# A change to a kernel

A Trainium2 kernel in raw Bass. Each change is traced through the code before it is run; then its result is given, and at the end why.

## The inputs

From the reference program:

~~~python
kernel_name = 'mk_gnn_resnorm_d4_gnn_r32_523c3a'
~~~

The reference program's inputs, by name, type and shape:

~~~text
x: float32 [3125, 128]
src: int32 [53125]
dst: int32 [53125]
edge_attr_128: float32 [53125, 128]
edge_type_2: int32 [53125]
edge_type_9: int32 [53125]
L0_gnn_memory: float32 [1, 128]
L0_gnn_gru_w_ih: float32 [384, 128]
L0_gnn_gru_w_hh: float32 [384, 128]
L0_gnn_gru_b_ih: float32 [384]
L0_gnn_gru_b_hh: float32 [384]
L0_gnn_wt_w: float32 [16384, 128]
L0_gnn_wt_b: float32 [16384]
L0_gnn_lin_b: float32 [128]
L1_gnn_W_data: float32 [128, 128]
L1_gnn_b_data: float32 [128]
L1_gnn_W_control: float32 [128, 128]
L1_gnn_b_control: float32 [128]
L1_gnn_W_self: float32 [128, 128]
L1_gnn_b_self: float32 [128]
L2_gnn_question_emb: float32 [1, 128]
L3_gnn_W_msg: float32 [128, 128]
L3_gnn_b_msg: float32 [128]
L3_gnn_edge_embed: float32 [9, 128]
L3_gnn_W_ih: float32 [384, 128]
L3_gnn_W_hh: float32 [384, 128]
L3_gnn_b_ih: float32 [384]
L3_gnn_b_hh: float32 [384]
~~~

## The kernel

This version passes the check below. Parts that the changes do not touch are left out, as marked.

~~~python
from contextlib import ExitStack
import concourse.bass as bass
from concourse import mybir
ALU = mybir.AluOpType
ACT = mybir.ActivationFunctionType
F32 = mybir.dt.float32
BF16 = mybir.dt.bfloat16
I32 = mybir.dt.int32
AXX = mybir.AxisListType.X
D = 128
N = 3125
E = 53125
B = 125
NB = N // B
G = 5
GB = NB // G
GW = GB * B
HALF = (313, 312)
T = E // B
CT = 25
NCH = T // CT
PIECE = GB * GW
ROW = 3136
NPIECE = G * G
W3 = 3
WIN = [(25 * c + 13) // 17 for c in range(NCH)]
KEYS = W3 * NB
SLOTS = NB * NB + NB
LANES = 128
KC = 4
RING = 4
OHR = 5
CAP_CUT = 0
ELEMS = NPIECE * 128 * ROW
F = 12
FN = F + 1
EPS = 1e-5
MAGIC = 12582912.0
FAR = 16777216.0
class Steps:
    def __init__(self, eng, sem):
        self.eng, self.sem, self.n = eng, sem, 0
    def __call__(self, ins):
        self.n += 1
        ins.then_inc(self.sem, 1)
        self.eng.wait_ge(self.sem, self.n)
def program(nc, x, src, dst, attr, ty2, ty9, mem, wih0, bih0, bhh0, wt, wtb, linb,
            wd, bd, wc, bc, ws, bs, quest, wmsg, bmsg, embed, wih, whh, bih, bhh, out):
    with ExitStack() as ctx:
        def sb(name, shape, dt=F32):
            return ctx.enter_context(nc.sbuf_tensor(name, shape, dt))
        def pb(name):
            return ctx.enter_context(nc.psum_tensor(name, [128, 512], F32))
        def sem(name):
            return ctx.enter_context(nc.semaphore(name))
        COUNT, CTRL, SIM = 0, 1, 2
        dts = [BF16, BF16, F32]
        dense = [nc.dram_tensor(n, [ELEMS + 128, 1], dt, kind="Internal").ap()
                 for n, dt in zip(("count_all", "count_ctrl", "sim_sum"), dts)]
        over = [nc.dram_tensor(n, [ELEMS + 128, 1], F32, kind="Internal").ap() for n in ("over_all", "over_ctrl")]
        def pieces(a):
            return a[0:ELEMS, :].rearrange("(q p n) o -> q p (n o)", p=128, n=ROW)
# ... lines 63 to 65 left out
        buckets = [nc.dram_tensor(f"bucket{k}", [LANES * SLOTS, 2], F32, kind="Internal").ap() for k in range(KC)]
        ring = sb("ring", [128, RING, 3200])
        xa = sb("xa", [128, NB, D])
        xb = sb("xb", [128, NB, D])
        xc = sb("xc", [128, NB, D])
        xT = sb("xT", [D, N])
# ... lines 72 to 75 left out
        work = sb("work", [128, GB * GW + 64])
        def part(at, shape, dt=F32, lanes=B):
            n = 1
            for d in shape:
                n *= d
            words = n if dt == F32 else (n + 1) // 2
            a = work[0:lanes, at:at + words]
            if dt != F32:
                a = a.bitcast(dt)[:, 0:n]
            if len(shape) == 2:
                a = a.rearrange("p (a b) -> p a b", b=shape[1])
            return a
# ... lines 88 to 96 left out
        norm2 = sb("norm2", [B, 2, CT])
        normr = sb("normr", [B, 2, CT])
        dots = sb("dots", [B, 2, CT])
        iot_i = sb("iot_i", [128, 129], I32)
        iot = sb("iot", [128, 129])
        ident = sb("ident", [128, 128])
        tri = sb("tri", [128, 128])
        before = sb("before", [B, B], BF16)
        ones_bf = sb("ones_bf", [128, 128], BF16)
        iota_bf = sb("iota_bf", [128, 128], BF16)
        zrow = sb("zrow", [128, 512], BF16)
        q_bc = sb("q_bc", [B, D])
        q_n = sb("q_n", [B, D])
# ... lines 110 to 117 left out
        r_t = part(2940, [8, CT])
        nov = sb("nov", [128, 4])
        nov_i = sb("nov_i", [1, 1], I32)
        fb = sb("fb", [128, 6, 30])
        kb = sb("kb", [B, B])
        kcol = sb("kcol", [B, 4])
        v3 = sb("v3", [B, 3])
# ... lines 125 to 161 left out
        row_s = ring[:, 1, 0:GB * GW].rearrange("p (r n) -> p r n", r=GB)
        back = ring[:, 2:4, :].rearrange("p a n -> p (a n)")
        bk = back[:, 0:KC * SLOTS * 2].rearrange("p (k s e) -> p k s e", k=KC, e=2)
        ohs = back[:, 5504:5504 + OHR * 64].bitcast(BF16).rearrange("p (o n) -> p o n", o=OHR)
        ohd = back[:, 3904:3904 + 1600].bitcast(BF16)[:, 0:OHR * 5 * B].rearrange("p (o m n) -> p o m n", o=OHR, m=5)
        featc = back.bitcast(BF16)[:, 0:SLOTS * F].rearrange("p (s f) -> p s f", f=F)
        fields = xs3[1][:, :, :, :].rearrange("p a b d -> p (a b d)").bitcast(F32)
        fld = fields[:, 0:6 * SLOTS].rearrange("p (n s) -> p n s", s=SLOTS)
        zero = fields[:, 0:2 * SLOTS]
        bank_sets = [ctx.enter_context(nc.psum_tensor(f"banks{i}", [128, 3, 512], F32)) for i in range(2)]
        acc = [bank_sets[0][:, 0, :], bank_sets[0][:, 1, :]]
        dn = [bank_sets[0][:, 2, :], bank_sets[1][:, 0, :]]
        tp = [bank_sets[1][:, 1, :], bank_sets[1][:, 2, :]]
        cnt = pb("cnt")
        gx = pb("gx")
        sets = [[acc[0], acc[1], dn[0]], [dn[1], tp[0], tp[1]]]
        names = """ld_edges ld_x ld_w ld_q zeroed iota_done consts prod_done square_done sums_done norm_in norm_out
            attr_in0 attr_in1 oh_ready table_ps0 table_ps1 ps_free slots_ready prefilled bucket_in
            nov_in nov_ps nov_ready fields_ready row_init oh_full oh_used group_ps evac rows_ready built
            tile_ready keyrow same_ready tile_sums idx_ready tile_done over_zero over_zero_b over_in over_used fbv
            cnt_init counts_psum counts_sb countsT_ps countsT_sb q_ssq q_norm q_ready
            gi gru_ready0 gru_rz gru_t gru_n u_ready wt_in0 wt_in1 wt_used nw_ready w_small
# ... lines 184 to 186 left out
        S = {n: sem(n) for n in names}
# ... lines 188 to 196 left out
        PASSES = [(COUNT, xs3[0]), (COUNT, xs3[1]), (CTRL, xs3[1]), (SIM, xc), (SIM, xa), (COUNT, xs3[0])]
        CPASS = {L0: 0, L1A: 1, L1B: 2, L3: 3}
        block = ctx.enter_context(nc.Block())
        def piece_loop(eng, body):
            with eng.Fori(0, G - 1) as a:
                body(6 * a, True, 155 * a)
                with eng.Fori(0, G) as b:
                    body(6 * a + b + 1, False, 155 * a + 25 * b + 30)
            body(24, True, 620)
        def tiles_of(r, diagonal):
            return [[5 * r + c] + ([25 + r] if diagonal and c == r else []) for c in range(GB)]
        def row_order(r, diagonal):
            n, at = sum(len(t) for q in range(r) for t in tiles_of(q, diagonal)), []
            for c, t in enumerate(tiles_of(r, diagonal)):
                at.append([(n + i, col) for i, col in enumerate(t)])
                n += len(t)
            return at
        @block.sync
        def _(sp):
            for n, a in enumerate((dst, src, ty2, ty9)):
# ... lines 217 to 222 left out
            for c in range(NCH):
# ... lines 224 to 226 left out
                for lo, hi in ((0, 112), (112, B)):
                    sp.dma_start(attr_buf[c % 2][lo:hi], attr_v[c, lo:hi]).then_inc(S[f"attr_in{c % 2}"], 16)
                if c == 1:
                    sp.dma_start(xa[0:B, :, :], x.rearrange("(b p) d -> p b d", p=B)).then_inc(S["ld_x"], 16)
            sp.wait_ge(S["sums_done"], NCH)
            for k in range(KC):
                sp.wait_ge(scat[k], 16 * len(range(k, T, KC)))
                sp.dma_start(bk[:, k, :, :], buckets[k].rearrange("(p s) e -> p s e", p=LANES)).then_inc(S["bucket_in"], 16)
            def rows(piece, diagonal, _):
                for r in range(GB):
                    sp.wait_ge(S["rows_ready"], 4 * (GB * piece + r + 1) + 4)
                    for m in range(2):
                        sp.dma_start(dense_v[m][bass.ds(piece, 1), :, r * GW:(r + 1) * GW].rearrange("a p n -> (a p) n"),
                                     row_c[:, r, m, :]).then_inc(row_out[r], 16)
                    sp.dma_start(dense_v[SIM][bass.ds(piece, 1), :, r * GW:(r + 1) * GW].rearrange("a p n -> (a p) n"),
                                 row_s[:, r, :]).then_inc(row_out[r], 16)
            piece_loop(sp, rows)
            for r in range(GB):
                sp.wait_ge(row_out[r], 48 * (NPIECE + 1))
            sp.sem_inc(S["built"], 1)
            sp.wait_ge(S["nov_ready"], 1)
            over_n = sp.value_load(nov_i[0:1, 0:1], min_val=0, max_val=E)
            with sp.If(over_n > 0):
# ... lines 250 to 256 left out
            for n, (m, _) in enumerate(PASSES):
                for g in range(G):
                    if m != SIM:
                        with sp.If(over_n > 0):
                            for s in range(NB):
                                at = (CPASS[n] * G + g) * NB + s
                                if at:
                                    sp.wait_ge(S["over_used"], at)
                                k, r = divmod(s, GB)
                                sp.dma_start(obuf[:, :], over_v[m][g * G + k][:, r * GW:(r + 1) * GW]).then_inc(S["over_in"], 16)
                    for k in range(G):
                        at = (n * G + g) * G + k
                        if at >= RING:
                            sp.wait_ge(S["piece_used"], at - RING + 1)
                        elif at == 2:
                            sp.wait_ge(S["counts_psum"], 1)
                        to = ring[:, at % RING, 0:PIECE] if m == SIM else ring[:, at % RING, 0:ROW // 2].bitcast(BF16)[:, 0:PIECE]
                        sp.dma_start(to, dense_v[m][g * G + k][:, 0:PIECE]).then_inc(piece_in[at % RING], 16)
            out_v = out.rearrange("(b p) d -> p b d", p=B)
            for g in range(G):
                sp.wait_ge(S["x_ready"], 3 * G + g + 1)
                sp.dma_start(out_v[:, g * GB:(g + 1) * GB, :], xa[0:B, g * GB:(g + 1) * GB, :]).then_inc(S["out_done"], 16)
            sp.wait_ge(S["out_done"], 16 * G)
        @block.gpsimd
        def _(pool):
            nc.gpsimd.iota(iot_i[:, 0:128], pattern=[[1, 128]], base=0, channel_multiplier=0).then_inc(S["iota_done"], 1)
            nc.gpsimd.iota(iot_i[:, 128:129], pattern=[[1, 1]], base=0, channel_multiplier=1).then_inc(S["iota_done"], 1)
            nc.gpsimd.memset(zero, 0.0).then_inc(S["zeroed"], 1)
            pool.wait_ge(S["prefilled"], 16 * KC)
            for t in range(T):
                if t % CT == 0:
                    pool.wait_ge(S["slots_ready"], t // CT + 1)
                if t >= KC:
                    pool.wait_ge(scat[t % KC], 16 * (t // KC))
                nc.gpsimd.indirect_dma_start(
                    buckets[t % KC], bass.IndirectOffsetOnAxis(ap=slot[:, t:t + 1], axis=0), rec[:, t, :], None,
                    bounds_check=LANES * SLOTS - 1, oob_is_err=False).then_inc(scat[t % KC], 16)
            pool.wait_ge(S["nov_ready"], 1)
            over_n = pool.value_load(nov_i[0:1, 0:1], min_val=0, max_val=E)
            with pool.If(over_n > 0):
                pool.wait_ge(S["built"], 1)
                nc.gpsimd.memset(obuf[:, :], 0.0).then_inc(S["over_zero"], 1)
                pool.wait_ge(S["over_zero_b"], 16 * 2 * NPIECE * GB)
                nc.gpsimd.memset(mark[:, :], 0.0).then_inc(S["tile_done"], 1)
                last_elem = pool.to_reg(ELEMS + 127)
                with pool.Fori(0, T) as t:
                    pool.wait_ge(S["idx_ready"], t + 1)
                    nc.gpsimd.tensor_tensor(mark[:, :], kcol[0:1, 0:1], kcol[0:1, 0:1], ALU.add)\
                        .then_inc(S["tile_done"], 1)
                    for m in range(3):
                        nc.gpsimd.indirect_dma_start(
                            over_dst[m], bass.IndirectOffsetOnAxis(ap=idx[:, 0:1], axis=0), s3[:, m:m + 1], None,
                            bounds_check=last_elem, oob_is_err=True, compute_op=ALU.add).then_inc(oscat[m], 16)
        @block.scalar
        def _(act):
# ... lines 312 to 328 left out
            for c in range(NCH + 1):
# ... lines 330 to 338 left out
                if c >= 1:
                    act.wait_ge(S["norm_in"], c)
                    nc.scalar.activation(normr[:, (c - 1) % 2, :], norm2[:, (c - 1) % 2, :], ACT.Sqrt).then_inc(S["norm_out"], 1)
            act.wait_ge(S["row_init"], 2)
            for r in range(GB):
                act.sem_inc(row_out[r], 48)
            act.sem_inc(S["rows_ready"], 4)
            def evacuate(piece, diagonal, _):
                for r in range(GB):
                    act.wait_ge(row_out[r], 48 * (piece + 1))
                    for h, (lo, hi) in enumerate(((0, 3), (3, 5))):
                        act.wait_ge(S["group_ps"], 10 * piece + 2 * r + h + 1)
                        ps = bank_sets[h][0:B, 0:hi - lo, :]
                        nc.scalar.copy(row_c[0:B, r, :, lo * B:hi * B].rearrange("p m (c n) -> p c m n", n=B),
                                       ps[:, :, 0:2 * B].rearrange("p c (m n) -> p c m n", m=2)).then_inc(S["rows_ready"], 1)
                        nc.scalar.copy(row_s[0:B, r, lo * B:hi * B].rearrange("p (c n) -> p c n", n=B),
                                       ps[:, :, 2 * B:3 * B]).then_inc(S["rows_ready"], 1)
            piece_loop(act, evacuate)
            for b in range(NB):
                act.wait_ge(S["countsT_ps"], b + 1)
                nc.scalar.copy(countsT[:, b * B:(b + 1) * B], tp[b % 2][0:FN, 0:B]).then_inc(S["countsT_sb"], 1)
            def transposed(turn):
                for c in range(7):
                    act.wait_ge(S["t_ready"], turn * 7 + c + 1)
                    lo, hi = c * 4, min(NB, c * 4 + 4)
                    nc.scalar.copy(xT[:, lo * B:hi * B], tp[c % 2][:, 0:(hi - lo) * B]).then_inc(S["t_free"], 1)
            USED = {L0: 0, L1B: G, L2A: 2 * G, L2B: 3 * G, L3: 4 * G}
            def group_out(n, g, to):
                act.wait_ge(S["piece_used"], G * (n * G + g + 1))
                if n != L1A and USED[n] + g > 0:
                    act.wait_ge(S["agg_used"], USED[n] + g)
                for h in range(2):
                    nc.scalar.copy(to[:, h * HALF[0]:h * HALF[0] + HALF[h]], acc[h][:, 0:HALF[h]]).then_inc(S["acc_free"], 1)
            def norm_part(k):
                act.wait_ge(S["xc_ready"], k + 1)
                nc.scalar.activation(sq[:, :, :], yc[:, :, :], ACT.Square).then_inc(S["sq_ready"], 1)
                act.wait_ge(S["sd_in"], k + 1)
                nc.scalar.activation(st[:, 2, :], st[:, 1, :], ACT.Sqrt, bias=epsc[0:B, 0:1], scale=1.0 / D).then_inc(S["sd_ready"], 1)
# ... lines 377 to 392 left out
            for g in range(G):
                group_out(L3, g, agg)
                for h in range(2):
                    w, lo = HALF[h], h * HALF[0]
                    act.wait_ge(S["msg_ready"], 2 * g + h + 1)
                    nc.scalar.copy(mT[:, lo:lo + w], dn[h][:, 0:w]).then_inc(S["m_ready"], 1)
                    act.wait_ge(S["gates_ready"], 2 * g + h + 1)
                    for k in range(2):
                        nc.scalar.activation(gr[:, k, lo:lo + w], tp[k][:, 0:w], ACT.Sigmoid, bias=b3s[:, k:k + 1]).then_inc(S["rz_ready"], 1)
                    act.wait_ge(S["n_in"], 2 * g + h + 1)
                    nc.scalar.activation(gr[:, 2, lo:lo + w], gr[:, 3, lo:lo + w], ACT.Tanh, bias=b3[:, 0, 2:3]).then_inc(S["n_ready"], 1)
                act.wait_ge(S["yt_ready"], g + 1)
                nc.scalar.copy(y[:, 0:4, :], dn[0][0:B, :].rearrange("p (b d) -> p b d", d=D)).then_inc(S["y_ready"], 1)
                nc.scalar.copy(y[:, 4, :], dn[1][0:B, 0:D]).then_inc(S["y_ready"], 1)
                norm_part(3 * G + g)
        @block.tensor
        def _(pe):
            pe.sem_inc(S["oh_used"], OHR)
            pe.wait_ge(S["ld_w"], 16 * 19)
            for k in range(3):
                last = nc.tensor.matmul(gx[:, k:k + 1], wih0_s[:, k * D:(k + 1) * D], mem_c[:, :], start=True, stop=True)
            last.then_inc(S["gi"], 1)
            pe.wait_ge(S["consts"], 1)
            for c in range(NCH):
                pe.wait_ge(S["oh_ready"], c + 1)
                for m, w in ((0, before[:, :]), (1, ones_bf[0:B, 0:B])):
                    for j in range(CT):
                        last = nc.tensor.matmul(acc[m][0:B, 0:KEYS], w, oh[:, j, :], start=(j == 0), stop=(j == CT - 1))
                    last.then_inc(S["table_ps0"], 1)
                if c == 0:
                    pe.wait_ge(S["u_ready"], 1)
                if c < 16:
                    pe.wait_ge(S[f"wt_in{c % 2}"], 16 * (c // 2 + 1))
                    for o in range(8):
                        last = nc.tensor.matmul(dn[1][:, c * 8 + o:c * 8 + o + 1], wtr[:, c % 2, o * D:(o + 1) * D], gru[:, 5:6],
                                                start=True, stop=True)
                    last.then_inc(S["wt_used"], 1)
            pe.wait_ge(S["nov_in"], 1)
            nc.tensor.matmul(gx[0:1, 8:9], nov[0:B, 0:1], nov[0:B, 1:2], start=True, stop=True).then_inc(S["nov_ps"], 1)
            nc.tensor.matmul(cnt[0:B, 0:NB * F], zrow[0:B, 0:B], zrow[0:B, 0:NB * F], start=True, stop=False,
                             skip_group_check=True).then_inc(S["cnt_init"], 1)
            pe.wait_ge(S["cnt_init"], 1)
            pe.wait_ge(S["nw_ready"], 1)
            def blocks(piece, diagonal, before_n):
                db0 = (piece * 13) // 64 * GB if isinstance(piece, int) else ((piece * 13) >> 6) * GB
                for r in range(GB):
                    for c, tiles in enumerate(row_order(r, diagonal)):
                        h = c // 3
                        ps = sets[h][c - 3 * h]
                        if c % 3 == 0:
                            pe.wait_ge(S["rows_ready"], 20 * piece + 4 * r + 2 * h + 2)
                        for i, (n, col) in enumerate(tiles):
                            o = n % OHR
                            pe.wait_ge(S["oh_full"], before_n + n + 1)
                            end = i == len(tiles) - 1
                            nc.tensor.matmul(ps[0:B, 0:3 * B], ohs[:, o, 0:B], ohd[:, o, 0:3, :].rearrange("p m n -> p (m n)"),
                                             start=(i == 0), stop=False, skip_group_check=True)
                            nc.tensor.matmul(ps[0:B, 2 * B:3 * B], ohs[:, o, 0:B], ohd[:, o, 3, :], start=False, stop=False,
                                             skip_group_check=True)
                            last = nc.tensor.matmul(ps[0:B, 2 * B:3 * B], ohs[:, o, 0:B], ohd[:, o, 4, :], start=False, stop=end,
                                                    skip_group_check=True)
                            if end and c in (2, 4):
                                last.then_inc(S["group_ps"], 1)
                            src_col = 25 * piece + col if col < 25 else 625 + db0 + (col - 25)
                            last = nc.tensor.matmul(cnt[0:B, bass.ds((db0 + c) * F, F)], ohd[:, o, 0, :],
                                                    featc[:, bass.ds(src_col, 1), :].rearrange("p a f -> p (a f)"),
                                                    start=False, stop=False, skip_group_check=True)
                            last.then_inc(S["oh_used"], 1)
            piece_loop(pe, blocks)
            pe.wait_ge(S["nov_ready"], 1)
            over_n = pe.value_load(nov_i[0:1, 0:1], min_val=0, max_val=E)
            with pe.If(over_n > 0):
                with pe.Fori(0, T) as t:
                    pe.wait_ge(S["tile_ready"], t + 1)
                    nc.tensor.transpose(tp[0][0:B, 0:B], kb[:, :], ident[0:B, 0:B]).then_inc(S["keyrow"], 1)
                    nc.tensor.matmul(cnt[0:B, 0:NB * F], ohoff[:, :], rhs12[:, :, :].rearrange("p b f -> p (b f)"),
                                     start=False, stop=False, skip_group_check=True)
                    pe.wait_ge(S["same_ready"], t + 1)
                    nc.tensor.matmul(tp[1][0:B, 0:3], same[:, :], v3[:, :], start=True, stop=True).then_inc(S["tile_sums"], 1)
            nc.tensor.matmul(cnt[0:B, 0:NB * F], zrow[0:B, 0:B], zrow[0:B, 0:NB * F], start=False, stop=True,
                             skip_group_check=True).then_inc(S["counts_psum"], 1)
            pe.wait_ge(S["rows_ready"], 20 * NPIECE + 4)
            pe.wait_ge(S["counts_sb"], 1)
            for b in range(NB):
                if b >= 2:
                    pe.wait_ge(S["countsT_sb"], b - 1)
                nc.tensor.transpose(tp[b % 2][0:FN, 0:B], counts[:, b, :], ident[0:B, 0:B]).then_inc(S["countsT_ps"], 1)
            pe.wait_ge(S["countsT_sb"], NB)
            def transposes(turn, xs):
                for c in range(7):
                    if turn * 7 + c >= 2:
                        pe.wait_ge(S["t_free"], turn * 7 + c - 1)
                    for b in range(c * 4, min(NB, c * 4 + 4)):
                        last = nc.tensor.transpose(tp[c % 2][:, (b % 4) * B:(b % 4 + 1) * B], xs[0:B, b, :], ident[0:B, 0:B])
                    last.then_inc(S["t_ready"], 1)
# ... lines 488 to 520 left out
            def linear(k, g, terms, bias):
                pe.wait_ge(S["h_ready"], k * G + g + 1)
                if k * G + g >= 1:
                    pe.wait_ge(S["lin_free"], k * G + g)
                for b in range(GB):
                    o = dn[b // 4][0:B, (b % 4) * D:(b % 4 + 1) * D]
                    for i, (lhs, base, w) in enumerate(terms):
                        nc.tensor.matmul(o, lhs[:, (base + b) * B:(base + b + 1) * B], w, start=(i == 0), stop=False)
                    last = nc.tensor.matmul(o, countsT[:, (g * GB + b) * B:(g * GB + b + 1) * B], bias, start=False, stop=True)
                last.then_inc(S["lin_ready"], 1)
# ... lines 531 to 557 left out
            for g in range(G):
# ... lines 559 to 567 left out
                for h in range(2):
# ... lines 569 to 579 left out
                    nc.tensor.matmul(gx[:, 0:w], wih_s[:, 2 * D:3 * D], m, start=True, stop=True)
                    nc.tensor.matmul(cnt[:, 0:w], whh_s[:, 2 * D:3 * D], hh, start=True, stop=True).then_inc(S["gates_ready"], 1)
                pe.wait_ge(S["yT_ready"], 2 * (g + 1))
                for b in range(GB):
                    last = nc.tensor.transpose(dn[b // 4][0:B, (b % 4) * D:(b % 4 + 1) * D], hT[:, b * B:(b + 1) * B], ident[:, :])
                last.then_inc(S["yt_ready"], 1)
        @block.vector
        def _(dve):
# ... lines 588 to 597 left out
            step(v.memset(nov[:, :], 1.0))
            dve.wait_ge(S["iota_done"], 2)
            step(v.tensor_copy(iot[:, :], iot_i[:, :]))
            step(v.tensor_copy(iota_bf[:, :], iot_i[:, 0:128]))
            lane = iot[:, 128:129]
            step(v.tensor_scalar(ident[:, :], iot[:, 0:128], lane, None, ALU.is_equal))
            step(v.tensor_scalar(before[:, :], iot[0:B, 0:B], lane[0:B], None, ALU.is_gt))
            step(v.tensor_tensor(earlier[:, :, :], iot[0:B, 0:CT].unsqueeze(1).to_broadcast([B, CT, CT]),
                                 iot[0:B, 0:CT].unsqueeze(2).to_broadcast([B, CT, CT]), ALU.is_lt))
            v.tensor_scalar(tri[:, :], iot[:, 0:128], lane, None, ALU.is_lt).then_inc(S["consts"], 1)
            dve.wait_ge(S["ld_q"], 16)
            step(v.tensor_tensor(q_n[:, :], q_bc[:, :], q_bc[:, :], ALU.mult))
# ... lines 610 to 630 left out
            def floor_div(o, i, by, t, mul=1.0, plus=0.0):
                step(v.tensor_scalar(t, i, mul / by, (plus + 0.5) / by - 0.5, ALU.mult, ALU.add))
                step(v.tensor_scalar(o, t, MAGIC, -MAGIC, ALU.add, ALU.add))
# ... lines 634 to 675 left out
            def one_hot_rows(c):
                v.tensor_tensor(oh[:, :, :], iot[0:B, 0:KEYS].unsqueeze(1).to_broadcast([B, CT, KEYS]),
                                key_c[:, c, :].unsqueeze(2).to_broadcast([B, CT, KEYS]), ALU.is_equal).then_inc(S["oh_ready"], 1)
# ... lines 679 to 712 left out
            v.tensor_copy(nov[0:B, 1:2], ones_bf[0:B, 0:1]).then_inc(S["nov_in"], 1)
            dve.wait_ge(S["nov_ps"], 1)
            v.tensor_copy(nov_i[:, :], gx[0:1, 8:9]).then_inc(S["nov_ready"], 1)
            dve.wait_ge(S["wt_used"], 16)
            v.tensor_tensor(nwT[:, :], dn[1][:, 0:D], wtb_s[:, :], ALU.add).then_inc(S["nw_ready"], 1)
            def split(i, xs, g):
                blk = slice(g * GB, (g + 1) * GB)
                hi, mid, lo = (xs3[i][0:B, n, blk, :] for n in range(3))
                step(v.tensor_copy(hi, xs[0:B, blk, :]))
                step(v.tensor_tensor(sp_t, xs[0:B, blk, :], hi, ALU.subtract))
                step(v.tensor_copy(mid, sp_t))
                v.tensor_tensor(lo, sp_t, mid, ALU.subtract).then_inc(S["split_ready"], 1)
                split_n[0] += 1
                dve.wait_ge(S["split_ready"], split_n[0])
# ... lines 727 to 733 left out
            S_row = v.memset(row_s.rearrange("p r n -> p (r n)"), 0.0)
            S_row.then_inc(S["row_init"], 2)
            dve.wait_ge(S["bucket_in"], 16 * KC)
            dve.wait_ge(S["prefilled"], 16 * KC)
            so_f, do_f, t1_f, hi_f, mid_f, lo_f = (fld[:, n, :] for n in range(6))
            w = [work[:, n * SLOTS:(n + 1) * SLOTS] for n in range(4)]
            step(v.tensor_tensor(w[0], bk[:, 0, :, 0], bk[:, 1, :, 0], ALU.add))
            step(v.tensor_tensor(w[1], bk[:, 0, :, 1], bk[:, 1, :, 1], ALU.add))
            for k in range(2, KC):
                step(v.tensor_tensor(w[0], w[0], bk[:, k, :, 0], ALU.add))
                step(v.tensor_tensor(w[1], w[1], bk[:, k, :, 1], ALU.add))
            rnd = back[:, 3904:3904 + SLOTS // 2].bitcast(BF16)
            step(v.tensor_copy(rnd, w[1]))
            step(v.tensor_copy(hi_f, rnd))
            step(v.tensor_tensor(w[2], w[1], hi_f, ALU.subtract))
            step(v.tensor_copy(rnd, w[2]))
            step(v.tensor_copy(mid_f, rnd))
            step(v.tensor_tensor(lo_f, w[2], mid_f, ALU.subtract))
            step(v.tensor_scalar(t1_f, w[0], 262144.0, None, ALU.is_ge))
            step(v.scalar_tensor_tensor(w[0], t1_f, -262144.0, w[0], ALU.mult, ALU.add))
            floor_div(w[3], w[0], 16384.0, w[1])
            step(v.scalar_tensor_tensor(w[0], w[3], -16384.0, w[0], ALU.mult, ALU.add))
            floor_div(w[2], w[0], 128.0, w[1])
            step(v.scalar_tensor_tensor(w[0], w[2], -128.0, w[0], ALU.mult, ALU.add))
            step(v.tensor_scalar(so_f, w[0], 1.0, None, ALU.subtract))
            step(v.tensor_scalar(do_f, w[2], 1.0, None, ALU.subtract))
            step(v.tensor_scalar(featc[:, :, 0], t1_f, 0.0, None, ALU.is_equal))
            step(v.tensor_copy(featc[:, :, 1], t1_f))
            step(v.memset(featc[:, :, 2], 1.0))
            step(v.tensor_tensor(featc[:, :, 3:12], w[3].unsqueeze(2).to_broadcast([128, SLOTS, 9]),
                                 iot[:, 0:9].unsqueeze(1).to_broadcast([128, SLOTS, 9]), ALU.is_equal))
            def one_hots(piece, diagonal, before_n):
                v.tensor_scalar(fb[:, :, 0:25], fld[:, :, bass.ds(25 * piece, 25)], 1.0, None, ALU.mult).then_inc(S["fields_ready"], 1)
                if diagonal:
                    g5 = 20 if isinstance(piece, int) else piece // 6 * 5
                    v.tensor_scalar(fb[:, :, 25:30], fld[:, :, bass.ds(625 + g5, GB)], 1.0, None, ALU.mult).then_inc(S["fields_ready"], 1)
                    dve.wait_ge(S["fields_ready"], DIAG_F(piece))
                else:
                    dve.wait_ge(S["fields_ready"], OFF_F(piece))
                for r in range(GB):
                    for tiles in row_order(r, diagonal):
                        for n, col in tiles:
                            o = n % OHR
                            dve.wait_ge(S["oh_used"], before_n + n + 1)
                            v.tensor_scalar(ohs[:, o, 0:B], iota_bf[:, 0:B], fb[:, 0, col:col + 1], None, ALU.is_equal)
                            v.tensor_scalar(ohd[:, o, 0, :], iota_bf[:, 0:B], fb[:, 1, col:col + 1], None, ALU.is_equal)
                            for m in range(1, 5):
                                last = v.tensor_scalar(ohd[:, o, m, :], iota_bf[:, 0:B], fb[:, 1, col:col + 1],
                                                       fb[:, 1 + m, col:col + 1], ALU.is_equal, ALU.mult)
                            last.then_inc(S["oh_full"], 1)
                dve.wait_ge(S["oh_full"], before_n + (30 if diagonal else 25))
                v.memset(mark2[:, :], 0.0)
            def DIAG_F(piece):
                return piece + (piece // 6 if isinstance(piece, int) else piece // 6) + 2
            def OFF_F(piece):
                return piece + (piece - 1) // 6 + 2
            piece_loop(dve, one_hots)
            dve.wait_ge(S["nov_ready"], 1)
            over_n = dve.value_load(nov_i[0:1, 0:1], min_val=0, max_val=E)
            with dve.If(over_n > 0):
# ... lines 794 to 800 left out
                    def lk(ins):
                        n_[0] += 1
                        ins.then_inc(S["fbv"], 1)
                        dve.wait_ge(S["fbv"], 3 + 13 * t + n_[0])
# ... lines 805 to 843 left out
            def layernorm(k, g, xo):
                step(v.tensor_reduce(st[:, 0, :], y[:, :, :], AXX, ALU.add))
                step(v.tensor_scalar(st[:, 0, :], st[:, 0, :], 1.0 / D, None, ALU.mult))
                v.tensor_tensor(yc[:, :, :], y[:, :, :], st[:, 0, :].unsqueeze(2).to_broadcast([B, GB, D]), ALU.subtract)\
                    .then_inc(S["xc_ready"], 1)
                dve.wait_ge(S["sq_ready"], k * G + g + 1)
                v.tensor_reduce(st[:, 1, :], sq[:, :, :], AXX, ALU.add).then_inc(S["sd_in"], 1)
                dve.wait_ge(S["sd_ready"], k * G + g + 1)
                step(v.reciprocal(st[:, 3, :], st[:, 2, :]))
                v.tensor_tensor(xo[0:B, g * GB:(g + 1) * GB, :], yc[:, :, :], st[:, 3, :].unsqueeze(2).to_broadcast([B, GB, D]),
                                ALU.mult).then_inc(S["x_ready"], 1)
                dve.wait_ge(S["x_ready"], k * G + g + 1)
            def relu_add(k, g, xs):
                dve.wait_ge(S["lin_ready"], k * G + g + 1)
                v.scalar_tensor_tensor(y[:, 0:4, :], dn[0][0:B, :].rearrange("p (b d) -> p b d", d=D), 0.0,
                                       xs[0:B, g * GB:g * GB + 4, :], ALU.max, ALU.add)
                v.scalar_tensor_tensor(y[:, 4, :], dn[1][0:B, 0:D], 0.0, xs[0:B, g * GB + 4, :], ALU.max, ALU.add)\
                    .then_inc(S["lin_free"], 1)
                dve.wait_ge(S["lin_free"], k * G + g + 1)
# ... lines 863 to 878 left out
            def mix(n, g, xs, to):
                dve.wait_ge(S["tr_ready"], (n - L2A) * G + g + 1)
                hd = halfdeg[:, g * GB:(g + 1) * GB].unsqueeze(2)
                v.tensor_tensor(yc[:, 0:4, :], dn[0][0:B, :].rearrange("p (b d) -> p b d", d=D),
                                hd[:, 0:4, :].to_broadcast([B, 4, D]), ALU.mult)
                v.tensor_tensor(yc[:, 4:5, :], dn[1][0:B, 0:D].unsqueeze(1), hd[:, 4:5, :].to_broadcast([B, 1, D]), ALU.mult)\
                    .then_inc(S["tr_free"], 1)
                dve.wait_ge(S["tr_free"], (n - L2A) * G + g + 1)
                dve.sem_inc(S["agg_used"], 1)
                step(v.scalar_tensor_tensor(to, xs[0:B, g * GB:(g + 1) * GB, :], 0.5, yc[:, :, :], ALU.mult, ALU.add))
# ... lines 889 to 917 left out
_INS = ['x', 'src', 'dst', 'edge_attr_128', 'edge_type_2', 'edge_type_9', 'L0_gnn_memory', 'L0_gnn_gru_w_ih',
# ... lines 919 to 922 left out
def kernel(**inputs):
# ... lines 924 to 927 left out
    def lay(name, a):
        if name == 'L0_gnn_wt_b':
            return a.reshape(D, D).T
        if 'gru_b' in name or name in ('L3_gnn_b_ih', 'L3_gnn_b_hh'):
            return a.reshape(3, D).T
        if '_W_' in name or '_w_ih' in name or name in ('L0_gnn_memory', 'L0_gnn_wt_w'):
            return a.T
        return a
    nc = _bacc.Bacc("TRN2", target_bir_lowering=False, num_devices=1)
    arrays, args = {}, []
    for name in _INS:
        a = _np.ascontiguousarray(lay(name, _np.asarray(inputs[name])))
        arrays[f"in_{name}"] = a
        args.append(nc.dram_tensor(f"in_{name}", a.shape, _mybir.dt.from_np(a.dtype), kind="ExternalInput").ap())
    args.append(nc.dram_tensor("out_0", (N, D), _mybir.dt.float32, kind="ExternalOutput").ap())
# ... lines 943 to 946 left out
~~~

## The check

Each version is built for the chip and then run in the instruction-level simulator with its race detector on. The run must end, and the outputs must be finite and agree with the reference within bounds. A version can fail by a data race, a semaphore race, a deadlock, NaN or inf, wrong values, a read of memory that it has not written, or a refusal by the build. The simulator fills memory that was never written with NaN and refuses most reads of bytes that still belong to an earlier tile. The race detector takes semaphore waits and drains, with what follows from them, as order. Queue order serves between TensorE's matmuls and transposes, except in the row-tile case below; on another engine it does not order a compute instruction's write after an earlier compute instruction's read, whatever the distance. It also counts as data races, when nothing orders them, two engines on one PSUM bank and 32-partition quadrant, reads included; two matmuls from different row tiles of one tiling mode into one bank and quadrant; and two Pool instructions in which different Q7 cores both read or both write the same 16 partitions, the cores being counted from each operand's start partition. A wait on an engine's compute instruction covers its earlier compute instructions. Most reads of SBUF or PSUM bytes last written under another tensor's name are refused, padding included.

## Change 1, to the kernel above

~~~diff
--- before.py
+++ after.py
@@ -29,7 +29,6 @@
 LANES = 128
 KC = 4
 RING = 4
-OHR = 5
 CAP_CUT = 0
 ELEMS = NPIECE * 128 * ROW
 F = 12
@@ -97,13 +96,13 @@
         norm2 = sb("norm2", [B, 2, CT])
         normr = sb("normr", [B, 2, CT])
         dots = sb("dots", [B, 2, CT])
-        iot_i = sb("iot_i", [128, 129], I32)
-        iot = sb("iot", [128, 129])
+        iot_i = sb("iot_i", [128, 257], I32)
+        iot = sb("iot", [128, 257])
         ident = sb("ident", [128, 128])
         tri = sb("tri", [128, 128])
         before = sb("before", [B, B], BF16)
         ones_bf = sb("ones_bf", [128, 128], BF16)
-        iota_bf = sb("iota_bf", [128, 128], BF16)
+        iota_bf = sb("iota_bf", [128, 256], BF16)
         zrow = sb("zrow", [128, 512], BF16)
         q_bc = sb("q_bc", [B, D])
         q_n = sb("q_n", [B, D])
@@ -118,7 +117,7 @@
         r_t = part(2940, [8, CT])
         nov = sb("nov", [128, 4])
         nov_i = sb("nov_i", [1, 1], I32)
-        fb = sb("fb", [128, 6, 30])
+        fb = sb("fb", [128, 4, 30])
         kb = sb("kb", [B, B])
         kcol = sb("kcol", [B, 4])
         v3 = sb("v3", [B, 3])
@@ -162,22 +161,27 @@
         row_s = ring[:, 1, 0:GB * GW].rearrange("p (r n) -> p r n", r=GB)
         back = ring[:, 2:4, :].rearrange("p a n -> p (a n)")
         bk = back[:, 0:KC * SLOTS * 2].rearrange("p (k s e) -> p k s e", k=KC, e=2)
-        ohs = back[:, 5504:5504 + OHR * 64].bitcast(BF16).rearrange("p (o n) -> p o n", o=OHR)
-        ohd = back[:, 3904:3904 + 1600].bitcast(BF16)[:, 0:OHR * 5 * B].rearrange("p (o m n) -> p o m n", o=OHR, m=5)
+        places = [work[:, :], xb[:, :, :].rearrange("p b d -> p (b d)"), xT[:, :]]
+        ohs = [a[:, 0:384].bitcast(BF16).rearrange("p (t n) -> p t n", n=128) for a in places]
+        ohs_f = [a[:, 384:1152].rearrange("p (t n) -> p t n", n=128) for a in places]
+        ohd = [a[:, 1152:1920].bitcast(BF16).rearrange("p (t m n) -> p t m n", m=2, n=128) for a in places]
+        ohsim = [a[:, 1920:2688].rearrange("p (t n) -> p t n", n=128) for a in places]
         featc = back.bitcast(BF16)[:, 0:SLOTS * F].rearrange("p (s f) -> p s f", f=F)
         fields = xs3[1][:, :, :, :].rearrange("p a b d -> p (a b d)").bitcast(F32)
-        fld = fields[:, 0:6 * SLOTS].rearrange("p (n s) -> p n s", s=SLOTS)
+        fld = fields[:, 0:5 * SLOTS].rearrange("p (n s) -> p n s", s=SLOTS)
         zero = fields[:, 0:2 * SLOTS]
         bank_sets = [ctx.enter_context(nc.psum_tensor(f"banks{i}", [128, 3, 512], F32)) for i in range(2)]
         acc = [bank_sets[0][:, 0, :], bank_sets[0][:, 1, :]]
         dn = [bank_sets[0][:, 2, :], bank_sets[1][:, 0, :]]
         tp = [bank_sets[1][:, 1, :], bank_sets[1][:, 2, :]]
+        flat = [a[0:B, :, :].rearrange("p a n -> p (a n)") for a in bank_sets]
+        ps_c = [a[:, 12:12 + 6 * B].rearrange("p (c m n) -> p c m n", m=2, n=B) for a in flat]
+        ps_s = [a[:, 1024:1024 + 3 * B].rearrange("p (c n) -> p c n", n=B) for a in flat]
         cnt = pb("cnt")
         gx = pb("gx")
-        sets = [[acc[0], acc[1], dn[0]], [dn[1], tp[0], tp[1]]]
         names = """ld_edges ld_x ld_w ld_q zeroed iota_done consts prod_done square_done sums_done norm_in norm_out
             attr_in0 attr_in1 oh_ready table_ps0 table_ps1 ps_free slots_ready prefilled bucket_in
-            nov_in nov_ps nov_ready fields_ready row_init oh_full oh_used group_ps evac rows_ready built
+            nov_in nov_ps nov_ready fields_ready row_init ohs_ready ohs_f_ready oh_full oh_used group_ps evac rows_ready built
             tile_ready keyrow same_ready tile_sums idx_ready tile_done over_zero over_zero_b over_in over_used fbv
             cnt_init counts_psum counts_sb countsT_ps countsT_sb q_ssq q_norm q_ready
             gi gru_ready0 gru_rz gru_t gru_n u_ready wt_in0 wt_in1 wt_used nw_ready w_small
@@ -199,18 +203,14 @@
         block = ctx.enter_context(nc.Block())
         def piece_loop(eng, body):
             with eng.Fori(0, G - 1) as a:
-                body(6 * a, True, 155 * a)
+                body(6 * a, True)
                 with eng.Fori(0, G) as b:
-                    body(6 * a + b + 1, False, 155 * a + 25 * b + 30)
-            body(24, True, 620)
-        def tiles_of(r, diagonal):
-            return [[5 * r + c] + ([25 + r] if diagonal and c == r else []) for c in range(GB)]
-        def row_order(r, diagonal):
-            n, at = sum(len(t) for q in range(r) for t in tiles_of(q, diagonal)), []
-            for c, t in enumerate(tiles_of(r, diagonal)):
-                at.append([(n + i, col) for i, col in enumerate(t)])
-                n += len(t)
-            return at
+                    body(6 * a + b + 1, False)
+            body(NPIECE - 1, True)
+        def place_of(r):
+            return r % 3, (2, 2, 5, 3, 3)[r]
+        def tiles_of(r, c, diagonal):
+            return [c] + ([GB] if diagonal and c == r else [])
         @block.sync
         def _(sp):
             for n, a in enumerate((dst, src, ty2, ty9)):
@@ -232,7 +232,7 @@
             for k in range(KC):
                 sp.wait_ge(scat[k], 16 * len(range(k, T, KC)))
                 sp.dma_start(bk[:, k, :, :], buckets[k].rearrange("(p s) e -> p s e", p=LANES)).then_inc(S["bucket_in"], 16)
-            def rows(piece, diagonal, _):
+            def rows(piece, diagonal):
                 for r in range(GB):
                     sp.wait_ge(S["rows_ready"], 4 * (GB * piece + r + 1) + 4)
                     for m in range(2):
@@ -279,8 +279,8 @@
             sp.wait_ge(S["out_done"], 16 * G)
         @block.gpsimd
         def _(pool):
-            nc.gpsimd.iota(iot_i[:, 0:128], pattern=[[1, 128]], base=0, channel_multiplier=0).then_inc(S["iota_done"], 1)
-            nc.gpsimd.iota(iot_i[:, 128:129], pattern=[[1, 1]], base=0, channel_multiplier=1).then_inc(S["iota_done"], 1)
+            nc.gpsimd.iota(iot_i[:, 0:256], pattern=[[1, 256]], base=0, channel_multiplier=0).then_inc(S["iota_done"], 1)
+            nc.gpsimd.iota(iot_i[:, 256:257], pattern=[[1, 1]], base=0, channel_multiplier=1).then_inc(S["iota_done"], 1)
             nc.gpsimd.memset(zero, 0.0).then_inc(S["zeroed"], 1)
             pool.wait_ge(S["prefilled"], 16 * KC)
             for t in range(T):
@@ -291,6 +291,13 @@
                 nc.gpsimd.indirect_dma_start(
                     buckets[t % KC], bass.IndirectOffsetOnAxis(ap=slot[:, t:t + 1], axis=0), rec[:, t, :], None,
                     bounds_check=LANES * SLOTS - 1, oob_is_err=False).then_inc(scat[t % KC], 16)
+            def widen(piece, diagonal):
+                for r in range(GB):
+                    o = ohs[place_of(r)[0]][:, 0:GB + diagonal, 0:B]
+                    pool.wait_ge(S["ohs_ready"], GB * piece + r + 1)
+                    nc.gpsimd.tensor_tensor(ohs_f[place_of(r)[0]][:, 0:GB + diagonal, 0:B], o, o, ALU.mult)\
+                        .then_inc(S["ohs_f_ready"], 1)
+            piece_loop(pool, widen)
             pool.wait_ge(S["nov_ready"], 1)
             over_n = pool.value_load(nov_i[0:1, 0:1], min_val=0, max_val=E)
             with pool.If(over_n > 0):
@@ -343,16 +350,15 @@
             for r in range(GB):
                 act.sem_inc(row_out[r], 48)
             act.sem_inc(S["rows_ready"], 4)
-            def evacuate(piece, diagonal, _):
+            def evacuate(piece, diagonal):
                 for r in range(GB):
                     act.wait_ge(row_out[r], 48 * (piece + 1))
                     for h, (lo, hi) in enumerate(((0, 3), (3, 5))):
                         act.wait_ge(S["group_ps"], 10 * piece + 2 * r + h + 1)
-                        ps = bank_sets[h][0:B, 0:hi - lo, :]
                         nc.scalar.copy(row_c[0:B, r, :, lo * B:hi * B].rearrange("p m (c n) -> p c m n", n=B),
-                                       ps[:, :, 0:2 * B].rearrange("p c (m n) -> p c m n", m=2)).then_inc(S["rows_ready"], 1)
+                                       ps_c[h][:, 0:hi - lo, :, :]).then_inc(S["rows_ready"], 1)
                         nc.scalar.copy(row_s[0:B, r, lo * B:hi * B].rearrange("p (c n) -> p c n", n=B),
-                                       ps[:, :, 2 * B:3 * B]).then_inc(S["rows_ready"], 1)
+                                       ps_s[h][:, 0:hi - lo, :]).then_inc(S["rows_ready"], 1)
             piece_loop(act, evacuate)
             for b in range(NB):
                 act.wait_ge(S["countsT_ps"], b + 1)
@@ -407,7 +413,7 @@
                 norm_part(3 * G + g)
         @block.tensor
         def _(pe):
-            pe.sem_inc(S["oh_used"], OHR)
+            pe.sem_inc(S["oh_used"], GB)
             pe.wait_ge(S["ld_w"], 16 * 19)
             for k in range(3):
                 last = nc.tensor.matmul(gx[:, k:k + 1], wih0_s[:, k * D:(k + 1) * D], mem_c[:, :], start=True, stop=True)
@@ -433,31 +439,34 @@
                              skip_group_check=True).then_inc(S["cnt_init"], 1)
             pe.wait_ge(S["cnt_init"], 1)
             pe.wait_ge(S["nw_ready"], 1)
-            def blocks(piece, diagonal, before_n):
-                db0 = (piece * 13) // 64 * GB if isinstance(piece, int) else ((piece * 13) >> 6) * GB
+            def blocks(piece, diagonal):
+                g5 = (NPIECE - 1) // 6 * GB if isinstance(piece, int) else ((piece * 13) >> 6) * GB
                 for r in range(GB):
-                    for c, tiles in enumerate(row_order(r, diagonal)):
+                    at, _ = place_of(r)
+                    pe.wait_ge(S["oh_full"], GB * piece + r + 1)
+                    pe.wait_ge(S["ohs_f_ready"], GB * piece + r + 1)
+                    for c in range(GB):
                         h = c // 3
-                        ps = sets[h][c - 3 * h]
                         if c % 3 == 0:
                             pe.wait_ge(S["rows_ready"], 20 * piece + 4 * r + 2 * h + 2)
-                        for i, (n, col) in enumerate(tiles):
-                            o = n % OHR
-                            pe.wait_ge(S["oh_full"], before_n + n + 1)
-                            end = i == len(tiles) - 1
-                            nc.tensor.matmul(ps[0:B, 0:3 * B], ohs[:, o, 0:B], ohd[:, o, 0:3, :].rearrange("p m n -> p (m n)"),
-                                             start=(i == 0), stop=False, skip_group_check=True)
-                            nc.tensor.matmul(ps[0:B, 2 * B:3 * B], ohs[:, o, 0:B], ohd[:, o, 3, :], start=False, stop=False,
-                                             skip_group_check=True)
-                            last = nc.tensor.matmul(ps[0:B, 2 * B:3 * B], ohs[:, o, 0:B], ohd[:, o, 4, :], start=False, stop=end,
-                                                    skip_group_check=True)
+                        tiles = tiles_of(r, c, diagonal)
+                        to = ps_c[h][:, c - 3 * h, :, :]
+                        for t in tiles:
+                            first, end = t == tiles[0], t == tiles[-1]
+                            nc.tensor.matmul(to.rearrange("p m n -> p (m n)"), ohs[at][:, t, 0:B], ohd[at][:, t, :, 0:B],
+                                             start=first, stop=False, skip_group_check=True)
+                            nc.tensor.matmul(to[:, 0, :], ohs[at][:, t, 0:B], ohd[at][:, t, 1, 0:B],
+                                             start=False, stop=end, skip_group_check=True)
+                            last = nc.tensor.matmul(ps_s[h][:, c - 3 * h, :], ohs_f[at][:, t, 0:B], ohsim[at][:, t, 0:B],
+                                                    start=first, stop=end, skip_group_check=True)
                             if end and c in (2, 4):
                                 last.then_inc(S["group_ps"], 1)
-                            src_col = 25 * piece + col if col < 25 else 625 + db0 + (col - 25)
-                            last = nc.tensor.matmul(cnt[0:B, bass.ds((db0 + c) * F, F)], ohd[:, o, 0, :],
-                                                    featc[:, bass.ds(src_col, 1), :].rearrange("p a f -> p (a f)"),
-                                                    start=False, stop=False, skip_group_check=True)
-                            last.then_inc(S["oh_used"], 1)
+                            src_col = 25 * piece + GB * r + c if t < GB else 625 + g5 + r
+                            for m in range(2):
+                                last = nc.tensor.matmul(cnt[0:B, bass.ds((g5 + c) * F, F)], ohd[at][:, t, m, 0:B],
+                                                        featc[:, bass.ds(src_col, 1), :].rearrange("p a f -> p (a f)"),
+                                                        start=False, stop=False, skip_group_check=True)
+                    last.then_inc(S["oh_used"], 1)
             piece_loop(pe, blocks)
             pe.wait_ge(S["nov_ready"], 1)
             over_n = pe.value_load(nov_i[0:1, 0:1], min_val=0, max_val=E)
@@ -598,8 +607,8 @@
             step(v.memset(nov[:, :], 1.0))
             dve.wait_ge(S["iota_done"], 2)
             step(v.tensor_copy(iot[:, :], iot_i[:, :]))
-            step(v.tensor_copy(iota_bf[:, :], iot_i[:, 0:128]))
-            lane = iot[:, 128:129]
+            step(v.tensor_copy(iota_bf[:, :], iot_i[:, 0:256]))
+            lane = iot[:, 256:257]
             step(v.tensor_scalar(ident[:, :], iot[:, 0:128], lane, None, ALU.is_equal))
             step(v.tensor_scalar(before[:, :], iot[0:B, 0:B], lane[0:B], None, ALU.is_gt))
             step(v.tensor_tensor(earlier[:, :, :], iot[0:B, 0:CT].unsqueeze(1).to_broadcast([B, CT, CT]),
@@ -735,20 +744,14 @@
             S_row.then_inc(S["row_init"], 2)
             dve.wait_ge(S["bucket_in"], 16 * KC)
             dve.wait_ge(S["prefilled"], 16 * KC)
-            so_f, do_f, t1_f, hi_f, mid_f, lo_f = (fld[:, n, :] for n in range(6))
+            so_f, code_f, do_f, sim_f, t1_f = (fld[:, n, :] for n in range(5))
             w = [work[:, n * SLOTS:(n + 1) * SLOTS] for n in range(4)]
             step(v.tensor_tensor(w[0], bk[:, 0, :, 0], bk[:, 1, :, 0], ALU.add))
             step(v.tensor_tensor(w[1], bk[:, 0, :, 1], bk[:, 1, :, 1], ALU.add))
             for k in range(2, KC):
                 step(v.tensor_tensor(w[0], w[0], bk[:, k, :, 0], ALU.add))
                 step(v.tensor_tensor(w[1], w[1], bk[:, k, :, 1], ALU.add))
-            rnd = back[:, 3904:3904 + SLOTS // 2].bitcast(BF16)
-            step(v.tensor_copy(rnd, w[1]))
-            step(v.tensor_copy(hi_f, rnd))
-            step(v.tensor_tensor(w[2], w[1], hi_f, ALU.subtract))
-            step(v.tensor_copy(rnd, w[2]))
-            step(v.tensor_copy(mid_f, rnd))
-            step(v.tensor_tensor(lo_f, w[2], mid_f, ALU.subtract))
+            step(v.tensor_copy(sim_f, w[1]))
             step(v.tensor_scalar(t1_f, w[0], 262144.0, None, ALU.is_ge))
             step(v.scalar_tensor_tensor(w[0], t1_f, -262144.0, w[0], ALU.mult, ALU.add))
             floor_div(w[3], w[0], 16384.0, w[1])
@@ -757,31 +760,36 @@
             step(v.scalar_tensor_tensor(w[0], w[2], -128.0, w[0], ALU.mult, ALU.add))
             step(v.tensor_scalar(so_f, w[0], 1.0, None, ALU.subtract))
             step(v.tensor_scalar(do_f, w[2], 1.0, None, ALU.subtract))
+            step(v.scalar_tensor_tensor(code_f, t1_f, 128.0, do_f, ALU.mult, ALU.add))
             step(v.tensor_scalar(featc[:, :, 0], t1_f, 0.0, None, ALU.is_equal))
             step(v.tensor_copy(featc[:, :, 1], t1_f))
             step(v.memset(featc[:, :, 2], 1.0))
             step(v.tensor_tensor(featc[:, :, 3:12], w[3].unsqueeze(2).to_broadcast([128, SLOTS, 9]),
                                  iot[:, 0:9].unsqueeze(1).to_broadcast([128, SLOTS, 9]), ALU.is_equal))
-            def one_hots(piece, diagonal, before_n):
-                v.tensor_scalar(fb[:, :, 0:25], fld[:, :, bass.ds(25 * piece, 25)], 1.0, None, ALU.mult).then_inc(S["fields_ready"], 1)
+            def one_hots(piece, diagonal):
+                v.tensor_scalar(fb[:, :, 0:25], fld[:, 0:4, bass.ds(25 * piece, 25)], 1.0, None, ALU.mult).then_inc(S["fields_ready"], 1)
                 if diagonal:
-                    g5 = 20 if isinstance(piece, int) else piece // 6 * 5
-                    v.tensor_scalar(fb[:, :, 25:30], fld[:, :, bass.ds(625 + g5, GB)], 1.0, None, ALU.mult).then_inc(S["fields_ready"], 1)
+                    g5 = (NPIECE - 1) // 6 * GB if isinstance(piece, int) else piece // 6 * GB
+                    v.tensor_scalar(fb[:, :, 25:30], fld[:, 0:4, bass.ds(625 + g5, GB)], 1.0, None, ALU.mult).then_inc(S["fields_ready"], 1)
                     dve.wait_ge(S["fields_ready"], DIAG_F(piece))
                 else:
                     dve.wait_ge(S["fields_ready"], OFF_F(piece))
                 for r in range(GB):
-                    for tiles in row_order(r, diagonal):
-                        for n, col in tiles:
-                            o = n % OHR
-                            dve.wait_ge(S["oh_used"], before_n + n + 1)
-                            v.tensor_scalar(ohs[:, o, 0:B], iota_bf[:, 0:B], fb[:, 0, col:col + 1], None, ALU.is_equal)
-                            v.tensor_scalar(ohd[:, o, 0, :], iota_bf[:, 0:B], fb[:, 1, col:col + 1], None, ALU.is_equal)
-                            for m in range(1, 5):
-                                last = v.tensor_scalar(ohd[:, o, m, :], iota_bf[:, 0:B], fb[:, 1, col:col + 1],
-                                                       fb[:, 1 + m, col:col + 1], ALU.is_equal, ALU.mult)
-                            last.then_inc(S["oh_full"], 1)
-                dve.wait_ge(S["oh_full"], before_n + (30 if diagonal else 25))
+                    at, ago = place_of(r)
+                    dve.wait_ge(S["oh_used"], GB * piece + r + GB + 1 - ago)
+                    last = v.tensor_tensor(ohs[at][:, 0:GB, 0:B], iota_bf[:, 0:B].unsqueeze(1).to_broadcast([128, GB, B]),
+                                           fb[:, 0, GB * r:GB * r + GB].unsqueeze(2).to_broadcast([128, GB, B]), ALU.is_equal)
+                    if diagonal:
+                        last = v.tensor_scalar(ohs[at][:, GB, 0:B], iota_bf[:, 0:B], fb[:, 0, 25 + r:26 + r], None, ALU.is_equal)
+                    last.then_inc(S["ohs_ready"], 1)
+                    for t in range(GB + diagonal):
+                        col = GB * r + t if t < GB else 25 + r
+                        v.tensor_scalar(ohd[at][:, t, :, :].rearrange("p m n -> p (m n)"), iota_bf[:, :], fb[:, 1, col:col + 1],
+                                        None, ALU.is_equal)
+                        last = v.tensor_scalar(ohsim[at][:, t, 0:B], iota_bf[:, 0:B], fb[:, 2, col:col + 1],
+                                               fb[:, 3, col:col + 1], ALU.is_equal, ALU.mult)
+                    last.then_inc(S["oh_full"], 1)
+                dve.wait_ge(S["oh_full"], GB * piece + GB)
                 v.memset(mark2[:, :], 0.0)
             def DIAG_F(piece):
                 return piece + (piece // 6 if isinstance(piece, int) else piece // 6) + 2
~~~

### Trace

1. Hunks in order.
- `OHR` is removed; `iot_i` and `iot` become 257 wide, `iota_bf` 256.
- `fb` becomes [128, 4, 30].
- `ohs`, `ohs_f`, `ohd`, `ohsim` become views in three places (`work`, `xb`, `xT`); `fld` has 5 fields; `ps_c`, `ps_s` replace `sets`; semaphores `ohs_ready`, `ohs_f_ready` are added.
- `piece_loop` loses its third argument; `place_of` is added and `tiles_of` changes.
- SP `rows` loses its third argument. Pool iotas are widened, and `widen` is added.
- ACT `evacuate` reads `ps_c`, `ps_s`. PE `blocks` is rewritten, with one `oh_used` per row.
- DVE: `lane` moves to column 256, the bf16 split of the sim is dropped, `code_f` is added, and `one_hots` writes a row at a time.

2. View sizes. Each place needs 2688 words: 384 words as bf16 give 6×128, 384:1152 gives 6×128 fp32, 1152:1920 gives 1536 bf16 = 6×2×128, and 1920:2688 gives 6×128. `work` has 5·625+64 = 3189 words, `xb` 25·128 = 3200, `xT` 3125. All have 128 partitions. The field block is 5·650 = 3250 words, less than the earlier 3900. All fit.

3. SBUF growth: 128·4 twice plus 128·2 is 1280 bytes, less 2·30·4 = 240 for `fb`, so 1040 bytes net per partition. Some allocations are in left-out lines, so no total can be formed.

4. PSUM placement. `ps_c` starts at word 12: c=0 is 12..261, c=1 is 262..511, c=2 is 512..761. 12+500 is exactly 512, so no matmul output crosses a bank. `ps_s` is 1024..1398, all in the third bank. The three-block ACT copy reads the same words, and `"p c m n"` matches shape [125, 3, 2, 125]. For h=1 only indices 0 and 1 are used.

5. Do the `start` flags destroy a partial sum, now that c=0 and c=1 share a bank? The Trainium skill's page on PSUM says a first matmul clears the bits of the whole bank in its quadrants, not the data. Row r=0, diagonal: c=0 takes t=0 with start=True, adds `ohd[...,1]` into m=0, then t=5 with start=False adds to both. Only after that does c=1 use start=True; c=0 is complete by then and its data stays. The sim matmul between them starts in bank 2 and `cnt` has its own bank, so neither clears an open count sum. For sim, tile 0 starts and tile 5 adds before c=1 starts. No loss. For r=2 the second tile falls at c=2, alone in bank 1, and behaves the same way.

6. Are the values the same? `code_f` = 128·t1 + do. A type-0 edge hits 0..124 (m=0); a type-1 edge hits 128..252 (m=1). Integers to 255 are exact in bf16. The first matmul gives type 0 and type 1; the second adds type 1 to m=0, giving all edges and control edges as before. An empty slot has do = -1 and t1 = 0, so its code is -1 and hits nothing. `cnt` gets both m halves, whose sum is the old dst one-hot. The sim is an fp32 one-hot times fp32, replacing hi+mid+lo; a product with 1.0 keeps it.

7. Columns. `fb` order is so, code, do, sim; the readers use 0, 1, 2, 3. `ohd` tile t has col 5r+t, and PE takes `src_col = 25*piece + GB*r + c` for t=c; extra tile 5 has `25 + r`, and PE uses `625 + g5 + r`. g5 for the last piece is 24//6·5 = 20, and the old (24·13)//64·5 is also 20. The loop expression for piece 23 is 299>>6 = 4, giving 20, unchanged. The diagonals 0, 6, 12, 18 give 0, 5, 10, 15 on both engines.

8. Place reuse. Global row R = 5p+r. r=0 uses place 0, last used by r=3 of the prior piece: 2 ago. r=1 follows r=4: 2. r=2 follows r=2: 5. r=3 follows r=0: 3. r=4 follows r=1: 3. The tuple (2,2,5,3,3) agrees. The wait is `GB*piece + r + GB + 1 - ago`, with 5 pre-incremented. R=0 waits 4, R=1 5, R=2 3, all met at once. R=3 waits 6, which is row 0 done. R=5 waits 9, which is rows 0..3 done. R=124 waits 127, which is rows 0..121 done, and 121 = 124-3. PE increments once per row, on the last `cnt` matmul. No cycle appears: PE row 0 needs DVE row 0 and Pool row 0.

9. May DVE overwrite `ohs` while Pool still reads it? PE waits `ohs_f_ready` R+1 before any matmul of the row, and DVE's `oh_used` wait follows PE's row, so Pool's read is inside that chain. May Pool overwrite `ohs_f` under PE? Pool waits `ohs_ready`, which DVE raises after its `oh_used` wait. Both orders are closed by waits. In a diagonal row `ohs_ready` sits on the later tensor_scalar, which covers the earlier tensor_tensor.

10. Pool legality. `tensor_tensor` has SBUF operands only, all starting at partition 0, so each core touches its own 16 partitions. It reads [:, 0:5 or 6, 0:125], all written by DVE that row. The scatter loop precedes `widen` and does not depend on it; DVE reaches `one_hots` only after `bucket_in`. PE's fp32 matmul has both operands fp32.

11. First piece against old contents. `w` uses `work[0:2600]`; every read of it goes through `step`, which waits before `one_hots`. Words 2600..2685, `xb` and `xT` may have earlier users in left-out lines. The printed chain `sums_done`, `scat`, `bucket_in`, `wt_used`, `nov_ps` puts the edge phase, scatters and weight matmuls before them. No conflicting access is printed.

12. Later writers. `xT` is written by ACT after `t_ready`, raised by PE after all blocks. SP reuses ring slot 2 after `counts_psum`, also after the blocks. The overflow branch writes `obuf`, `mark`, `same` and `ohoff`, whose places are left out. If one lay in `xb`, PE's last `cnt` reads would matter, since `built` follows `group_ps` rather than the final `cnt` matmul. The printed lines do not show such an alias.

13. `fb` rewrite: the loop ends with `dve.wait_ge(S["oh_full"], GB * piece + GB)`, which is 5 after piece 0 and 125 after piece 24; it covers all DVE reads. `fields_ready`: piece 6 expects 6+1+2 = 9, and pieces 0..5 give 2+5 = 7 plus 2.

14. PE against ACT. `rows_ready` for r=1, h=0 waits 6: the initial 4 plus both copies of row 0, h=0. h=1 waits 8. `group_ps` is on the sim matmul at c=2 or 4, after every count write of that set, and the following `cnt` matmuls use another bank. No two engines share a bank without a wait.

15. First matmul shapes: output [125, 250], moving operand [128, 2, 125] with a gap of 3 per half. Both have 250 elements in the same order. Is a mismatch of rank refused? No printed line shows such a check, and the encoding takes step/count pairs for each operand.

16. Weighing: sums, recycling and bank placement all close. The riskiest new access is Pool's read of `ohs` and write of `ohs_f` in recycled places, closed by `pe.wait_ge(S["ohs_f_ready"], GB * piece + r + 1)` together with DVE's `oh_used` wait. What remains is unseen aliasing of `work`, `xb`, `xT` and the SBUF total. The forecast is a pass.

Verdict before the run: it passes the check (chance of passing: 75 in 100).

### Result

The version passed the check.

## Why change 1 passed

A near version failed with a data race:

~~~text
RaceCondition: Single-core race (core 0)
WRITE(work) without proper synchronization with prior op READ(work) which is PE instruction #985, but this WRITE is only synchronized with PE instructions through #983.
Prior Instruction I-5570 :  PE Matmult out=[dt.float32@banks0_set+12:[[1536, 125], [1, 125]]] in=[dt.bfloat16@work_set+2432:[[6378, 128], [1, 125]], dt.bfloat16@work_set:[[6378, 128], [1, 125]]] start_tensor_calc=False stop_tensor_calc=False tile_size=(128, 128) tile_position=(0, 0) 
[cut]
~~~

From that version to this one:

~~~diff
--- before.py
+++ after.py
@@ -458,4 +458,8 @@
                             nc.tensor.matmul(to[:, 0, :], ohs[at][:, t, 0:B], ohd[at][:, t, 1, 0:B],
                                              start=False, stop=end, skip_group_check=True)
+                            last = nc.tensor.matmul(ps_s[h][:, c - 3 * h, :], ohs_f[at][:, t, 0:B], ohsim[at][:, t, 0:B],
+                                                    start=first, stop=end, skip_group_check=True)
+                            if end and c in (2, 4):
+                                last.then_inc(S["group_ps"], 1)
                             src_col = 25 * piece + GB * r + c if t < GB else 625 + g5 + r
                             for m in range(2):
@@ -463,11 +467,5 @@
                                                         featc[:, bass.ds(src_col, 1), :].rearrange("p a f -> p (a f)"),
                                                         start=False, stop=False, skip_group_check=True)
-                            last_s = nc.tensor.matmul(ps_s[h][:, c - 3 * h, :], ohs_f[at][:, t, 0:B], ohsim[at][:, t, 0:B],
-                                                      start=first, stop=end, skip_group_check=True)
-                        if c == 2:
-                            last_s.then_inc(S["group_ps"], 1)
-                        elif c == 4:
-                            last_s.then_inc(S["group_ps"], 1)
-                            pe.sem_inc(S["oh_used"], 1)
+                    last.then_inc(S["oh_used"], 1)
             piece_loop(pe, blocks)
             pe.wait_ge(S["nov_ready"], 1)
~~~

The easiest place to break is the reuse of the one-hot places. DVE rewrites a place after `dve.wait_ge(S["oh_used"], GB * piece + r + GB + 1 - ago)`, so each increment must mean that PE has finished reading the row. Here `last.then_inc(S["oh_used"], 1)` hangs on the row's last count matmul. The check's rule that a wait on an engine's compute instruction covers its earlier compute instructions then covers every read of that row.

The near version issued `pe.sem_inc(S["oh_used"], 1)` after the row, attached to no matmul. The Trainium skill's PSUM page says that a sequencer-only increment waits for dispatch, not completion.

The message fits. `work_set+2432` is 2·1152 + 128, which is `ohd[at][:, 0, 1, 0:B]` in place 0. The output at +12 with `stop_tensor_calc=False` is tile 0 of c=0 with a second tile to follow, so row 0 of a diagonal piece. The unordered WRITE(work) is likely row 3's, the next user of place 0. The covered range stops at #983, two before the matmul of the message: that is the zeroing `cnt` matmul, which PE had waited for with `pe.wait_ge(S["cnt_init"], 1)`.

PE also waits on `ohs_f_ready`, so Pool's read of `ohs` precedes the PE increment that frees the place.

On a chip. No chip run of this version is shown, and a pass in the simulator leaves that open.

The trace in hindsight. Step 8 decided it: its waits recount correctly (6 at R=3, 9 at R=5, 127 at R=124), and it notes the increment "on the last `cnt` matmul". It does not say why attachment matters, and step 16 calls Pool's access riskiest, while the near run broke on `oh_used`.

Step 11, "Words 2600..2685": the last word written in the place is 1920 + 5·128 + 124 = 2684.

Steps 3, 11 and 12 rested on left-out lines, and step 15 on no printed check being seen. The pass settles the space, the operand form and the aliasing for the simulated run. Whether the overflow branch ran is not shown.

To carry over. When one semaphore increment per row replaces one per tile to free operand buffers, check that it is attached to the row's last matmul that reads them or to a later one, and is not a bare `sem_inc` on the queue with no wait or drain before it that covers that matmul.
